# A change to a kernel

A Trainium2 kernel in Tile. Each change is traced through the code before it is run; then its result is given, and at the end why.

## The inputs

From the reference program:

~~~python
kernel_name = 'mk_hybrid_d2_jaxref_r8_0173d2'
~~~

The reference program's inputs, by name, type and shape:

~~~text
L0_attn_a_u: float32 [8, 512, 128]
L0_attn_a_a_params: float32 [64]
L0_attn_a_B_w: float32 [128, 128]
L0_attn_a_C_w: float32 [128, 128]
L0_attn_a_D: float32 [128]
L0_attn_b_Wq: float32 [4, 128, 128]
L0_attn_b_bq: float32 [4, 128]
L0_attn_b_Wk: float32 [4, 128, 128]
L0_attn_b_bk: float32 [4, 128]
L0_attn_b_Wv: float32 [4, 128, 128]
L0_attn_b_bv: float32 [4, 128]
L0_attn_b_Wo: float32 [4, 128, 128]
L0_attn_b_bo: float32 [4, 128]
L0_attn_b_W1: float32 [4, 128, 512]
L0_attn_b_b1: float32 [4, 512]
L0_attn_b_W2: float32 [4, 512, 128]
L0_attn_b_b2: float32 [4, 128]
L0_attn_b_ln1_s: float32 [4, 128]
L0_attn_b_ln1_b: float32 [4, 128]
L0_attn_b_ln2_s: float32 [4, 128]
L0_attn_b_ln2_b: float32 [4, 128]
L0_attn_b_lnf_s: float32 [128]
L0_attn_b_lnf_b: float32 [128]
L0_ffn_W1: float32 [512, 128]
L0_ffn_b1: float32 [512]
L0_ffn_W2: float32 [128, 512]
L0_ffn_b2: float32 [128]
L0_ffn_scale: float32 []
L1_attn_a_ln1_g: float32 [128]
L1_attn_a_ln1_b: float32 [128]
L1_attn_a_Wqkv: float32 [128, 384]
L1_attn_a_bqkv: float32 [384]
L1_attn_a_Wo: float32 [128, 128]
L1_attn_a_bo: float32 [128]
L1_attn_a_ln2_g: float32 [128]
L1_attn_a_ln2_b: float32 [128]
L1_attn_a_W1: float32 [128, 512]
L1_attn_a_b1: float32 [512]
L1_attn_a_W2: float32 [512, 128]
L1_attn_a_b2: float32 [128]
L1_attn_b_up_w: float32 [256, 128]
L1_attn_b_gate_w: float32 [256, 128]
L1_attn_b_conv_w: float32 [256, 4]
L1_attn_b_conv_b: float32 [256]
L1_attn_b_q_w: float32 [64, 256]
L1_attn_b_k_w: float32 [64, 256]
L1_attn_b_g_w: float32 [64, 256]
L1_attn_b_g_b: float32 [64]
L1_attn_b_tau_w: float32 [64, 256]
L1_attn_b_tau_b: float32 [64]
L1_attn_b_ig_w1: float32 [16, 256]
L1_attn_b_ig_w2: float32 [256, 16]
L1_attn_b_ig_b2: float32 [256]
L1_attn_b_residual_weight: float32 [256]
L1_attn_b_norm_weight: float32 [256]
L1_attn_b_down_w: float32 [128, 256]
L1_ffn_norm_scale: float32 [128]
L1_ffn_w_router: float32 [8, 128]
L1_ffn_w_up: float32 [8, 704, 128]
L1_ffn_w_down: float32 [8, 128, 352]
~~~

## The kernel

This version passes the check below. Parts that the changes do not touch are left out, as marked.

~~~python
import math
from contextlib import ExitStack, contextmanager
import numpy as np
import concourse.bass as bass
import concourse.tile as tile
from concourse import mybir
from concourse._compat import with_exitstack
F32 = mybir.dt.float32
I32 = mybir.dt.int32
AF = mybir.ActivationFunctionType
ALU = mybir.AluOpType
AX = mybir.AxisListType
PSUM = bass.MemoryType.PSUM
SYNC = mybir.DependencyInfo(mybir.DependencyClass.Sync, mybir.DependencyReason.DATA)
P = 128
B = 8
# ... lines 17 to 23 stand in the diff
def braid(steps, width=2, lag=4):
    steps, live = iter(steps), []
    more = True
    while more or live:
# ... lines 28 to 32 left out
        for one in list(live):
# ... lines 34 to 36 left out
def pipeline(make, count, ages, side=None, every=0, first=0):
    live = {}
    done = 0
    for now in range(min(ages), count + max(ages)):
        for age in ages:
            n = now - age
            if 0 <= n < count:
                if n not in live:
                    live[n] = make(n)
                next(live[n], None)
            done += 1
            if side is not None and now >= first and done % every == 0:
                next(side, None)
ORDER = mybir.DependencyInfo(mybir.DependencyClass.NoSync, mybir.DependencyReason.DATA)
@contextmanager
def in_program_order(tc, *loose):
    block = tc.nc.cur_bb
    first = len(block.bb.instructions)
    yield
    assert tc.nc.cur_bb is block
    engines = (mybir.EngineType.PE, mybir.EngineType.DVE, mybir.EngineType.Activation, mybir.EngineType.Pool)
    last = {}
    for i in block.bb.instructions[first:]:
        if i.engine in engines:
            group = next((one[i.name] for one in loose if i.name in one), None)
            before = last.setdefault(i.engine, {})
            for other, names in before.items():
                if group is None or other != group:
                    for name in names:
                        tc.add_manual_dep(i, name, ORDER, reason="the order in which it is written")
            if group is None:
                before.clear()
            before.setdefault(group, []).append(i.name)
class Net:
    def __init__(self, ctx, tc, drams, offsets):
        self.tc, self.nc = tc, tc.nc
        self.drams, self.offsets = drams, offsets
        self.const = ctx.enter_context(tc.tile_pool(name="const", bufs=1))
        self.small = ctx.enter_context(tc.tile_pool(name="small", bufs=4))
        self.bufs = {}
        self.turn = 0
        self.x = self.const.tile([P, B * NT, D], F32, name="x")
        self.packs = {}
    @contextmanager
    def working(self):
        with self.tc.tile_pool(name="work", bufs=2, side="right") as self.work:
            yield
    @contextmanager
    def banks(self, **bufs):
        before = self.bufs
        with self.tc.tile_pool(name="psum", bufs=2, space=PSUM, reuse_waits="tile") as self.psum:
            self.bufs = bufs
            yield
        self.bufs = before
    def ps(self, shape, tag="a"):
        tag = tag if tag in self.bufs else "a"
        return self.psum.tile(shape, F32, tag=tag, name=f"ps_{tag}", bufs=self.bufs[tag])
    def load(self, name, pool=None, queue=None, parts=1, rows=None):
        dram = self.drams[name]
        n = dram.shape[1]
        if rows:
            dram = dram.to_broadcast([rows, n])
        t = (pool or self.const).tile([dram.shape[0], n], dram.dtype, name=f"w_{name}")
        step = -(-n // parts)
        for at in range(0, n, step):
            to = min(at + step, n)
            (queue or self.nc.sync).dma_start(t[:, at:to], dram[:, at:to])
        fields = {}
        for key, (at, shape) in self.offsets[name].items():
            v = t[:, at : at + math.prod(shape)]
            if len(shape) == 2:
                v = v.rearrange("p (a b) -> p a b", b=shape[1])
            elif len(shape) == 3:
                v = v.rearrange("p (a b c) -> p a b c", b=shape[1], c=shape[2])
            fields[key] = v
        self.packs[name] = fields
        return fields
    def evac(self, out, in_):
        self.turn += 1
        if self.turn % 2:
            self.nc.scalar.copy(out, in_)
        else:
            self.nc.vector.tensor_copy(out, in_)
    def rsqrt(self, out, in_, n, eps, scale=1.0):
# ... lines 121 to 128 left out
        st = self.small.tile([P, n, 6], F32, name="ln_st")
        mv = self.small.tile([P, n, 2], F32, name="ln_mv")
        rs = self.small.tile([P, n], F32, name="ln_rs")
# ... lines 132 to 136 left out
    def norm_end(self, src, dst, found, split=False):
        nc = self.nc
        mv, rs = found
# ... lines 140 to 152 left out
    def flip(self, src, dst, scale=None, bias=None, tag="b"):
        nc = self.nc
        pt = self.ps([P, NT, P], tag)
        for t in range(NT):
            nc.tensor.transpose(pt[:, t, :], src[:, t, :], self.ident)
        flat = pt.rearrange("p t d -> p (t d)")
# ... lines 159 to 178 left out
    with tc.tile_pool(name="rot", bufs=1) as pool, tc.tile_pool(name="rot_t", bufs=2) as tmp:
# ... lines 180 to 219 left out
        for at in range(0, lv, 4):
# ... lines 221 to 239 left out
        nc.vector.tensor_scalar(dg, k.ident, k.col["D"], None, ALU.mult)
# ... lines 241 to 250 left out
    with tc.tile_pool(name="lora", bufs=2) as pool:
# ... lines 252 to 260 left out
            left = pool.tile([4, 2, D], F32, name="left")
            nc.vector.tensor_scalar(left, pt[:, 0:2, :], k.col["scale"][0:4, :], None, ALU.mult)
# ... lines 263 to 293 left out
        braid((steps(b) for b in range(B)), lag=2)
# ... lines 295 to 302 left out
def mlp_down(k, g, w2):
    nc = k.nc
    py = k.ps([P, NT, D], "c")
    for t in range(NT):
        for c in range(4):
            nc.tensor.matmul(
# ... lines 309 to 321 stand in the diff
    w = k.packs["e"]
    col, row = k.col, k.packs["erow"]
    H, DK, L, WIDTH = 16, 8, 4, 3
    with tc.tile_pool(name="enc1", bufs=1) as one, tc.tile_pool(name="enc", bufs=2) as pool:
# ... lines 326 to 349 left out
                nc.vector.scalar_tensor_tensor(xb, z, math.sqrt(D), w["pos"], ALU.mult, ALU.add)
# ... lines 351 to 395 left out
            nc.vector.tensor_tensor(kv, kv, w["own"], ALU.mult)
            yield
            at = pool.tile([P, NT, D], F32, name="at")
# ... lines 399 to 459 left out
        with in_program_order(tc):
            pipeline(
                steps,
                L * B,
                (2, 0, -1, 3, -2, 1, 0, 2, -1, 4, 1, 0, 2, 1, 0, 2, 1, 0, 3, -2),
            )
# ... lines 466 to 472 stand in the diff
        one = stack.enter_context(tc.tile_pool(name="cau1", bufs=1))
        top = one.tile([P, 2, B], F32, name="top")
        within = stack.enter_context(ExitStack())
        pool = within.enter_context(tc.tile_pool(name="cau", bufs=2))
# ... lines 477 to 482 left out
        made = {}
# ... lines 484 to 599 left out
        def all_rounds():
            run(keyed(0))
            valued(0)
            waiting, after = [], []
            po = None
            for n in range(10 * B + 4):
                b, j = divmod(n, 10)
                if b < B:
# ... lines 608 to 610 left out
                    waiting.append(turn[j] + (scores(b, turn[j][2]),))
                if len(waiting) > 2 or b == B and waiting:
                    of, p, cells, prs = waiting.pop(0)
# ... lines 614 to 673 left out
        else:
# ... lines 675 to 678 left out
            pb = k.ps([P, B])
            nc.tensor.matmul(pb, w["block8"], prod, start=True, stop=True)
            worst = k.small.tile([P, 1], F32, name="worst")
            nc.vector.tensor_reduce(worst, pb, AX.X, ALU.max)
# ... lines 683 to 689 stand in the diff
        yield
        z = pool.tile([P, NT, D], F32, name="z", bufs=3)
        k.norm_end(x, z, found, split=True)
        k.add_bias(z, row["l_bo"])
        yield
        pt = k.ps([P, NT, P], "b")
# ... lines 696 to 702 left out
        found = k.norm_start(z)
# ... lines 704 to 706 left out
        k.norm_end(z, hn, found, split=True)
# ... lines 708 to 719 left out
        py = k.ps([P, NT, D], "c")
# ... lines 721 to 730 left out
def blend(*streams):
    live = [[iter(one), 0, n] for one, n in streams]
    while live:
        one = min(live, key=lambda l: (l[1] + 1) / l[2])
        one[1] += 1
        if next(one[0], live) is live:
            live.remove(one)
def blank_slots(k, groups):
    nc, tc = k.nc, k.tc
    slots = []
    for i, seqs in enumerate(groups):
        n = tiles_of(seqs)
        one = tc.dram_tile([n * P, D + 2], F32, name=f"slots{i}")
# ... lines 744 to 746 left out
class Group:
    def __init__(self, number, first, seqs, slots, given):
        self.number, self.first, self.seqs = number, first, seqs
        self.n = seqs * NT
        self.tiles = tiles_of(seqs)
        self.slots, self.given = slots, given
# ... lines 753 to 769 stand in the diff
        tc = self.k.tc
        if rows:
            tc.declare_no_dep(made.ins, group=rows[0].name, reason="no two of them write the same row")
            tc.add_manual_dep(made.ins, rows[0].name, SYNC, reason="what it overwrites")
        group = rows[0].name if rows else made.ins.name
        tc.add_to_no_dep_group(group, made.ins)
        self.loose[made.ins.name] = group
        rows.append(made.ins)
    def steps(self, b):
# ... lines 779 to 781 left out
        at = (b - g.first) * NT
        st = k.small.tile([P, NT, 6], F32, name="ln_st")
        mv = k.small.tile([P, NT, 2], F32, name="ln_mv")
        v = k.small.tile([P, 2, NT], F32, name="m_v")
        rs = k.small.tile([P, 2, NT], F32, name="m_rs")
# ... lines 787 to 793 left out
        to = g.xn[:, at : at + NT, 0:D]
        up = k.small.tile([P, NT], F32, name="m_up")
# ... lines 796 to 813 left out
        pt = k.ps([P, NT, P], "b")
        for t in range(NT):
            nc.tensor.transpose(pt[:, t, :], to[:, t, :], k.ident)
        xt = self.pool.tile([P, NT, P], F32, name="xnt", bufs=2)
        nc.scalar.activation(xt, pt, AF.Copy, scale=k.col["m_ns"])
        yield
        ps = k.ps([P, NT, self.E], "b")
# ... lines 821 to 824 left out
    def choose(self, g):
        k, nc, pool, E = self.k, self.k.nc, self.pool, self.E
        w = k.packs["m"]
        n, TILES, BIG = g.n, g.tiles, 1.0e30
        i_ = g.number
        r = pool.tile([P, 7, n, E], F32, name="rt")
        s = g.s
        e, key, hot1, s2, hot2, hot, at = (r[:, i] for i in range(7))
# ... lines 833 to 836 left out
        nc.vector.tensor_scalar(g.xn[:, :, D], w["slot"][:, 0:n], float(n * P), None, ALU.add)
# ... lines 838 to 852 left out
        flat = hot.rearrange("p t e -> p (t e)")
        parts = k.ps([P, 2, n, E], "b")
        nc.tensor.matmul(parts[:, 0], w["before"], flat, start=True, stop=True)
        nc.tensor.matmul(parts[:, 1], k.all1, flat, start=True, stop=True)
        by = pool.tile([P, 3, E, n], F32, name="rby")
        num, run, res = (by[:, i] for i in range(3))
# ... lines 859 to 874 left out
        steps = w["iota"][:, None, 0:n].to_broadcast([P, E, n])
# ... lines 876 to 892 left out
        g.pos = pool.tile([P, 2, n], I32, name=f"rpos{i_}")
        for i, one in enumerate((hot1, hot2)):
# ... lines 895 to 897 left out
        nc.vector.tensor_scalar(m[:, 6:8, :], m[:, 6:8, :], float(TILES * P - 1), None, ALU.min)
        nc.vector.tensor_copy(g.pos, m[:, 6:8, :])
        nc.vector.tensor_copy(g.xn[:, :, D + 1], m[:, 6, :])
# ... lines 901 to 907 stand in the diff
            q[0:1, 1, None, :].to_broadcast([1, TILES, E]),
            ALU.is_ge,
        )
        nc.vector.tensor_reduce(ex, own, AX.X, ALU.add)
# ... lines 912 to 918 stand in the diff
        nc.vector.tensor_reduce(m[:, 1, :], e, AX.X, ALU.add)
        nc.vector.reciprocal(m[:, 2, :], m[:, 1, :])
        nc.vector.tensor_tensor(e, e, wide(2), ALU.mult)
        yield
# ... lines 923 to 933 stand in the diff
                    in_=g.xn[:, t, :],
# ... lines 935 to 949 stand in the diff
        TILES, HID, ALL = g.tiles, self.HID, g.n * P
        fours = {}
        class Four:
            pass
        def fetch(f):
            if f * 4 >= TILES:
# ... lines 956 to 963 stand in the diff
        def turned(f):
# ... lines 965 to 967 left out
            m = one.m
# ... lines 969 to 981 stand in the diff
                first[:, 0:m], first[:, 0:m], -float(ALL), one.xr[:, 0:m, D], ALU.mult, ALU.add
            )
            nc.vector.tensor_tensor(one.to[:, 0:m], first[:, 0:m], none[:, 0:m], ALU.add)
        def across(hid):
# ... lines 986 to 1012 stand in the diff
            g.ready.extend(fresh)
            fresh.clear()
            if i < TILES:
# ... lines 1016 to 1025 left out
                pg, pv = k.ps([P, HID]), k.ps([P, HID])
                xt = one.xt[:, j, :]
                nc.tensor.matmul(pg, xt, w["experts"][:, bass.ds(o + HID, HID)], start=True, stop=True)
# ... lines 1029 to 1078 stand in the diff
        for t in range(NT):
            xt = k.x[:, b * NT + t, :]
            for i in range(2):
                at = q * NT + t
                nc.vector.scalar_tensor_tensor(
                    xt, g.got[q][i][:, t, :], g.c[:, i, at : at + 1], xt, ALU.mult, ALU.add
# ... lines 1085 to 1184 stand in the diff
    0.33330005407333374,
    -0.24954558908939362,
# ... lines 1187 to 1193 left out
def gated_steps(k, one, pool):
    nc = k.nc
    w = k.packs["g"]
    col = k.col
    DI, K, RANK = 256, 64, 16
    BOUND, LARGE = 60.0, 1e12
    down = one.tile([P, 2, D], F32, name="down_n")
    for c in range(2):
        nc.scalar.activation(down[:, c, :], w["down"][:, c, :], AF.Copy, scale=col["g_nw"][:, c : c + 1])
    first = one.tile([P, RANK], F32, name="first")
# ... lines 1204 to 1210 left out
    ones = one.tile([P, 1], F32, name="ones_col")
# ... lines 1212 to 1219 left out
    rows = [slice(0, 64), slice(64, 128)]
    cw = col["g_cw"]
    def tmp(name, bufs=1):
        return pool.tile([P, S], F32, name=name, bufs=bufs)
    def steps(pair):
        two = [2 * pair, 2 * pair + 1]
# ... lines 1226 to 1233 stand in the diff
        zts = []
        for z in zs:
            pt = k.ps([P, NT, P], "b")
# ... lines 1237 to 1243 left out
        for hb in range(2):
# ... lines 1245 to 1247 left out
                nc.tensor.matmul(px, w["up"][:, c * P : (c + 1) * P], zts[hb], start=True, stop=True)
# ... lines 1249 to 1258 left out
        for hb in range(2):
# ... lines 1260 to 1262 left out
        for hb in range(2):
# ... lines 1264 to 1275 left out
        pg, pt = keyed(2), keyed(3)
        gb = col["g_gb"]
        nc.scalar.activation(tau, pt, AF.Sigmoid, bias=col["g_tb"])
        nc.scalar.activation(v, pg, AF.Identity, bias=gb)
        nc.scalar.activation(r, pg, AF.Relu, bias=gb)
        nc.scalar.activation(u, v, AF.Abs)
# ... lines 1282 to 1288 stand in the diff
                    t = at + j
# ... lines 1290 to 1298 left out
        nc.scalar.activation(u, u, AF.Exp, scale=-1.0)
# ... lines 1300 to 1309 left out
        ke, qe = tmp("ke", 2), tmp("qe", 2)
# ... lines 1311 to 1313 left out
        nc.scalar.activation(qe, pq, AF.Copy, scale=K**-0.5)
# ... lines 1315 to 1324 left out
                nc.tensor.matmul(pn[:, t, i, :], sq[i][:, t * P : (t + 1) * P], w["two"], start=True, stop=True)
# ... lines 1326 to 1328 left out
        nc.scalar.activation(lg, g, AF.Ln, bias=tiny)
        nc.vector.tensor_scalar(nn, pn, 1e-24, None, ALU.max)
        nc.gpsimd.tensor_tensor(rn, nn[:, :, 0, :], k.mhalf[:, 0:1, None].to_broadcast([P, NT, 2]), ALU.pow)
# ... lines 1332 to 1345 stand in the diff
        nc.vector.tensor_tensor(lg, lg, tau, ALU.mult)
        yield
        nc.vector.tensor_tensor(lg, lg, cum, ALU.add)
        last = cum.rearrange("p (c t) -> p c t", t=P)[:, :, P - 1]
        ends = k.small.tile([P, NT], F32, name="g_end")
        edges = k.small.tile([P, NT], F32, name="g_edge")
# ... lines 1352 to 1355 left out
        nc.vector.tensor_scalar(k.bad[:, 2 + 2 * pair : 3 + 2 * pair], most[:, 0:1], BOUND, None, ALU.is_gt)
        nc.scalar.activation(lg, lg, AF.Exp)
# ... lines 1358 to 1364 stand in the diff
                    vts[hb][:, t, :], vts[hb][:, t, :], rn[:, t, hb : hb + 1], px[:, j, :], ALU.mult, ALU.mult
# ... lines 1366 to 1375 left out
        pt = k.ps([P, NT - 1, P], "b")
# ... lines 1377 to 1381 left out
        for hb in range(2):
            acc = pool.tile([P, NT, P], F32, name="acc")
# ... lines 1384 to 1399 stand in the diff
        for hb in range(2):
            sg = pool.tile([P, 2, S], F32, name="sg")
            for c in range(2):
                pg = k.ps([P, S])
# ... lines 1404 to 1407 left out
        for vc in range(2):
            vs = slice(vc * P, (vc + 1) * P)
            pos = [k.ps([P, S]), k.ps([P, S])]
            for c in range(NT):
                at = slice(c * P, (c + 1) * P)
                for hb in range(2):
# ... lines 1414 to 1420 stand in the diff
                nc.vector.tensor_tensor(xg, xg, sgs[hb][:, vc, :], ALU.mult)
            yield
        done = []
        for hb in range(2):
            b, xg, x2 = two[hb], shs[hb], sgs[hb]
            nc.scalar.activation(x2, xg, AF.Square)
            py, pz = k.ps([P, NT, D], "c"), k.ps([P, NT], "b")
# ... lines 1428 to 1439 left out
        for b, py, rs in done:
# ... lines 1441 to 1445 left out
def gated_general(k):
# ... lines 1447 to 1449 left out
    col = k.col
    DI, K, C = 256, 64, 64
    NC = S // C
    with tc.tile_pool(name="gen1", bufs=1) as one, tc.tile_pool(name="gen", bufs=2) as pool:
# ... lines 1454 to 1459 left out
        ones = one.tile([P, 1], F32, name="ones_col")
        nc.gpsimd.memset(ones, 1.0)
        for pair in range(B // 2):
            zts, shs, sgs = [], [], []
            vt = pool.tile([P, NC, DI], F32, name="vt", bufs=1)
# ... lines 1465 to 1475 left out
                    nc.tensor.matmul(px, w["up"][:, c * P : (c + 1) * P], zt, start=True, stop=True)
# ... lines 1477 to 1506 left out
                        nc.tensor.matmul(px[rows, j, :], zts[hb][:, at], w["up"], start=True, stop=True)
# ... lines 1508 to 1523 left out
            def tmp(name):
                return pool.tile([P, S], F32, name=name, bufs=1)
# ... lines 1526 to 1617 left out
            st = pool.tile([P, NC, DI], F32, name="st", bufs=1)
# ... lines 1619 to 1629 left out
            for hb in range(2):
# ... lines 1631 to 1660 left out
                for t in range(NT):
                    xt = k.x[:, b * NT + t, :]
                    nc.vector.scalar_tensor_tensor(xt, py[:, t, :], rs[:, t : t + 1], xt, ALU.mult, ALU.add)
@with_exitstack
def net_kernel(ctx: ExitStack, tc: tile.TileContext, drams, offsets, out):
    nc = tc.nc
    k = Net(ctx, tc, drams, offsets)
    for b in range(B):
        nc.sync.dma_start(k.xb(b), drams["u"][b].rearrange("(t p) d -> p t d", p=P))
    k.ident = k.load("ident", queue=nc.scalar)["ident"]
# ... lines 1671 to 1678 stand in the diff
    nc.gpsimd.memset(k.all1, 1.0)
    k.blank = k.const.tile([P, D + 2], F32, name="blank")
# ... lines 1681 to 1690 left out
    work = ExitStack()
# ... lines 1692 to 1694 left out
    k.load("f", w_f.enter_context(tc.tile_pool(name="w_f", bufs=1, side="right")), nc.scalar)
    k.row = k.load("row", queue=nc.gpsimd, rows=P)
    k.load("erow", p_e, nc.gpsimd, rows=P)
# ... lines 1698 to 1704 stand in the diff
    w_a.close()
    slots = [blank_slots(k, one) for one in GROUPS]
    with k.banks(**usual):
# ... lines 1708 to 1710 left out
    w_e.close()
    late = ctx.enter_context(tc.tile_pool(name="w_m", bufs=1))
# ... lines 1713 to 1718 stand in the diff
        lora_block(k)
    w_f.close()
    nc.sync.dma_start(saved, flat)
# ... lines 1722 to 1732 stand in the diff
        pw = k.ps([1, P])
        nc.tensor.transpose(pw, worst, k.ident)
        flag = k.const.tile([1, 1], F32, name="flag")
# ... lines 1736 to 1739 left out
    with tc.If(large > 0):
        nc.sync.dma_start(flat, saved)
        slots = [blank_slots(k, one) for one in GROUPS]
# ... lines 1743 to 1763 stand in the diff
        self.rows, self.dtype = rows, dtype
        self.parts, self.offsets, self.at = [], {}, 0
    def add(self, name, a):
        a = np.asarray(a)
        assert a.dtype == self.dtype and a.shape[0] <= self.rows, (name, a.dtype, a.shape)
        flat = a.reshape(a.shape[0], -1)
        if a.shape[0] < self.rows:
            flat = np.concatenate([flat, np.zeros((self.rows - a.shape[0], flat.shape[1]), self.dtype)])
        self.parts.append(flat)
        self.offsets[name] = (self.at, tuple(a.shape[1:]))
        self.at += flat.shape[1]
    def array(self):
        return np.ascontiguousarray(np.concatenate(self.parts, axis=1))
# ... lines 1777 to 1789 left out
    half = D // 2
    freq = np.exp(np.arange(half, dtype=f) * f(-math.log(10000.0) / (half - 1))).astype(f)
    pos = ((np.arange(S, dtype=f) + f(1.0))[:, None] * freq[None, :]).astype(f).astype(np.float64)
    pos = np.concatenate([np.sin(pos), np.cos(pos)], axis=-1).astype(f)
# ... lines 1794 to 1821 left out
def _layout(inp):
    c = _constants()
    x = {name: np.asarray(a) for name, a in inp.items()}
    ae, be, fe = (lambda n: x["L0_attn_a_" + n]), (lambda n: x["L0_attn_b_" + n]), (lambda n: x["L0_ffn_" + n])
    la, lb, lf = (lambda n: x["L1_attn_a_" + n]), (lambda n: x["L1_attn_b_" + n]), (lambda n: x["L1_ffn_" + n])
    zeros = lambda *s: np.zeros(s, np.float32)
    ident = Pack(P)
# ... lines 1829 to 1848 left out
    wqkv, bqkv = la("Wqkv"), la("bqkv")
# ... lines 1850 to 1859 left out
    again = Pack(P)
# ... lines 1861 to 1870 left out
    experts = np.concatenate([lf("w_up").transpose(0, 2, 1), down], axis=2)
# ... lines 1872 to 1885 left out
    col = Pack(P)
# ... lines 1887 to 1902 left out
    col.add("g_rw", lb("residual_weight").reshape(2, P).T)
# ... lines 1904 to 1917 stand in the diff
    return arrays, {n: p.offsets for n, p in packs.items()}
def kernel(**inputs):
# ... lines 1920 to 1924 left out
    for name, a in laid.items():
        arrays[f"in_{name}_dram"] = a
        drams[name] = nc.dram_tensor(f"in_{name}_dram", a.shape, mybir.dt.from_np(a.dtype), kind="ExternalInput").ap()
# ... lines 1928 to 1932 left out
~~~

## The check

Each version is built for the chip and then run in the instruction-level simulator with its race detector on. The run must end, and the outputs must be finite and agree with the reference within bounds. A version can fail by a data race, a semaphore race, a deadlock, NaN or inf, wrong values, a read of memory that it has not written, or a refusal by the build. The simulator fills memory that was never written with NaN and refuses most reads of bytes that still belong to an earlier tile. Tile gives a tile its slot at its first write; tiles of one tag take their slots in the order in which the code first writes them, while other ready work may be reordered; a deadlock over slots is found when the kernel is built.

## Change 1, to the kernel above

~~~diff
--- before.py
+++ after.py
@@ -17,7 +17,7 @@
 S = 512
 D = 128
 NT = S // P
-GROUPS = ((3, 5), (4, 4))
+GROUPS = ((4, 4), (2, 4, 2))
 MOST = max(max(g) for g in GROUPS)
 def tiles_of(seqs):
     return (2 * seqs * S + 8 * (P - 1)) // P
@@ -309,13 +309,11 @@
                 py[:, t, :], g[:, c, t * P : (t + 1) * P], w2[:, c, :], start=(c == 0), stop=(c == 3)
             )
     return py
-def project(k, at, w, bias=None, tag="c"):
+def project(k, at, w, tag="c"):
     nc = k.nc
     py = k.ps([P, NT, D], tag)
     for t in range(NT):
-        nc.tensor.matmul(py[:, t, :], at[:, t * P : (t + 1) * P], w, start=True, stop=bias is None)
-        if bias is not None:
-            nc.tensor.matmul(py[:, t, :], k.ones, bias[0:1], start=False, stop=True)
+        nc.tensor.matmul(py[:, t, :], at[:, t * P : (t + 1) * P], w, start=True, stop=True)
     return py
 def encoder_block(k):
     nc, tc = k.nc, k.tc
@@ -466,7 +464,7 @@
 def attention_block(k, o, general=False):
     nc, tc = k.nc, k.tc
     w = k.packs["l"]
-    col, row = k.col, k.row
+    col, row = k.col, k.packs["lrow"]
     H, DK = 16, 8
     BOUND = 60.0
     with ExitStack() as stack:
@@ -683,7 +681,7 @@
             nc.vector.tensor_scalar(k.bad[:, 0:1], worst, BOUND, None, ALU.is_gt)
 def attended_steps(k, o, pool):
     nc = k.nc
-    w, col, row = k.packs["l"], k.col, k.row
+    w, col, row = k.packs["l"], k.col, k.packs["lrow"]
     def steps(b):
         x = k.xb(b)
         found = k.norm_start(x)
@@ -753,17 +751,17 @@
         self.rows, self.back, self.got, self.ready = [], [], {}, []
 class Experts:
     E, HID, ROW = 8, 352, 1088
-    def __init__(self, k, slots, keep, room, out=None):
-        self.k, self.keep, self.pool, self.out = k, keep, room, out
+    def __init__(self, k, name, slots, keep, room, work=None, out=None):
+        self.k, self.name, self.keep, self.pool, self.p3, self.out = k, name, keep, room, work, out
         self.loose = {}
-        self.groups = []
+        self.groups, self.todo = [], []
         first = 0
         for i, (seqs, taken, given) in enumerate(slots):
-            g = Group(i, first, seqs, taken, given)
-            g.xn = room.tile([P, g.n, D + 2], F32, name=f"xn{i}")
-            g.s = room.tile([P, g.n, self.E], F32, name=f"rs{i}")
-            self.groups.append(g)
+            self.groups.append(Group(i, first, seqs, taken, given))
             first += seqs
+        for i, g in enumerate(self.groups):
+            g.xn = room.tile([P, g.n, D + 2], F32, name=f"xn{i % 2}")
+            g.s = room.tile([P, g.n, self.E], F32, name=f"rs{i % 2}")
     def group_of(self, b):
         return next(g for g in self.groups if g.first <= b < g.first + g.seqs)
     def apart(self, rows, made):
@@ -901,7 +899,7 @@
         yield
         own = pool.tile([1, TILES, E], F32, name="rown")
         ex = pool.tile([1, TILES], F32, name="rex")
-        g.off = self.keep.tile([1, TILES], I32, name=f"roff{i_}")
+        g.off = self.keep.tile([1, TILES], I32, name=f"{self.name}_off{i_}")
         nc.vector.tensor_tensor(
             own,
             w["iota"][0:1, 0:TILES, None].to_broadcast([1, TILES, E]),
@@ -912,7 +910,7 @@
         nc.vector.tensor_scalar(ex, ex, float(E - 1), float(self.ROW), ALU.min, ALU.mult)
         nc.vector.tensor_copy(g.off, ex)
         yield
-        g.c = self.keep.tile([P, 2, n], F32, name=f"rc{i_}")
+        g.c = self.keep.tile([P, 2, n], F32, name=f"{self.name}_c{i_}")
         nc.vector.tensor_tensor(e, s, wide(0), ALU.subtract)
         nc.scalar.activation(e, e, AF.Exp)
         yield
@@ -923,11 +921,14 @@
         for i, one in enumerate((hot1, hot2)):
             nc.vector.tensor_tensor(key, one, e, ALU.mult)
             nc.vector.tensor_reduce(g.c[:, i, :], key, AX.X, ALU.add)
-        yield
-    def scatter(self, g):
+        self.todo.extend((g, t, i) for t in range(g.n) for i in range(2))
+        yield
+    def posts(self, many, upto=0):
         nc = self.k.nc
-        for t in range(g.n):
-            for i in range(2):
+        while many and not (upto and all(len(g.back) == g.tiles for g in self.groups[:upto])):
+            given = [g for g in self.groups if g.ready]
+            if self.todo and sum(len(g.ready) for g in given) < 5:
+                g, t, i = self.todo.pop(0)
                 made = nc.gpsimd.indirect_dma_start(
                     out=g.slots,
                     out_offset=bass.IndirectOffsetOnAxis(ap=g.pos[:, i, t : t + 1], axis=0),
@@ -935,15 +936,24 @@
                     in_offset=None,
                 )
                 self.apart(g.rows, made)
-                yield
-    @contextmanager
-    def tiling(self):
-        tc, nc = self.k.tc, self.k.nc
-        with tc.tile_pool(name="moe3", bufs=3, reuse_waits="tile") as self.p3:
-            self.hids = [self.p3.tile([P, 3, P], F32, name=f"hid{i}", bufs=1) for i in range(3)]
-            for one in self.hids:
-                nc.gpsimd.memset(one[:, 2, self.HID - 2 * P :], 0.0)
-            yield
+                many -= 1
+            elif given:
+                g = given[0]
+                yr, to = g.ready.pop(0)
+                made = nc.gpsimd.indirect_dma_start(
+                    out=g.given,
+                    out_offset=bass.IndirectOffsetOnAxis(ap=to, axis=0),
+                    in_=yr,
+                    in_offset=None,
+                )
+                self.apart(g.back, made)
+                many -= 1
+            yield
+    def hidden(self):
+        self.hids = [self.p3.tile([P, 3, P], F32, name=f"hid{i}", bufs=1) for i in range(3)]
+        for one in self.hids:
+            self.k.nc.gpsimd.memset(one[:, 2, self.HID - 2 * P :], 0.0)
+        return self.hids
     def tiles(self, g):
         k, tc, nc, p3 = self.k, self.k.tc, self.k.nc, self.p3
         w = k.packs["m"]
@@ -956,8 +966,9 @@
                 return
             one = fours[f] = Four()
             one.m = min(4, TILES - 4 * f)
-            one.xr = p3.tile([P, 4, D + 2], F32, name="xr")
+            one.xr = p3.tile([P, 4, D + 2], F32, name="xr", bufs=3)
             rows = slice(4 * f * P, (4 * f + one.m) * P)
+            assert len(g.rows) == 2 * g.n
             got = nc.sync.dma_start(one.xr[:, 0 : one.m, :], g.slots[rows].rearrange("(t p) d -> p t d", p=P))
             for row in g.rows:
                 tc.add_manual_dep(got.ins, row.name, SYNC, reason="any of them may write here")
@@ -969,13 +980,14 @@
             pt = k.ps([P, 4, P], "b")
             for j in range(m):
                 nc.tensor.transpose(pt[:, j, :], one.xr[:, j, 0:D], k.ident)
-            one.xt = p3.tile([P, 4, P], F32, name="xt")
+            one.xt = p3.tile([P, 4, P], F32, name="xt", bufs=2)
             nc.scalar.activation(one.xt[:, 0:m, :], pt[:, 0:m, :], AF.Copy, scale=k.col["m_ns"])
-            first = p3.tile([P, 4], F32, name="first")
-            none = p3.tile([P, 4], F32, name="none")
+            first = p3.tile([P, 4], F32, name="first", bufs=2)
+            none = p3.tile([P, 4], F32, name="none", bufs=2)
             held = one.xr[:, 0:m, D + 1]
             slot = w["slot"][:, 4 * f : 4 * f + m]
-            one.to = p3.tile([P, 4], I32, name="to", bufs=10)
+            one.to = p3.tile([P, 4], I32, name="to", bufs=6)
+            one.yr = p3.tile([P, 4, D], F32, name="yr", bufs=4)
             nc.vector.scalar_tensor_tensor(none[:, 0:m], held, 0.0, slot, ALU.is_lt, ALU.mult)
             nc.vector.tensor_tensor(first[:, 0:m], held, slot, ALU.is_equal)
             nc.vector.scalar_tensor_tensor(
@@ -986,27 +998,21 @@
             pt = k.ps([P, 3, P], "b")
             for q in range(3):
                 nc.tensor.transpose(pt[:, q, :], hid[:, q, :], k.ident)
-            gt = p3.tile([P, 3, P], F32, name="gt")
-            k.evac(gt, pt)
+            gt = p3.tile([P, 3, P], F32, name="gt", bufs=2)
+            nc.scalar.copy(gt, pt)
             return gt
         def down(i, o, gt):
             one, j = fours[i // 4], i % 4
-            if j == 0:
-                one.py = k.ps([P, 4, D], "c")
-                one.yr = p3.tile([P, 4, D], F32, name="yr", bufs=10)
+            py = k.ps([P, D], "y")
             for q in range(3):
                 nc.tensor.matmul(
-                    one.py[:, j, :],
-                    gt[:, q, :],
-                    w["experts"][:, bass.ds(o + 2 * HID + q * D, D)],
-                    start=(q == 0),
-                    stop=(q == 2),
+                    py, gt[:, q, :], w["experts"][:, bass.ds(o + 2 * HID + q * D, D)], start=(q == 0), stop=(q == 2)
                 )
-            if j == one.m - 1:
-                nc.scalar.copy(one.yr[:, 0 : one.m, :], one.py[:, 0 : one.m, :])
-                fresh.extend((one.yr[:, q, :], one.to[:, q : q + 1]) for q in range(one.m))
+            nc.scalar.copy(one.yr[:, j, :], py)
+            fresh.append((one.yr[:, j, :], one.to[:, j : j + 1]))
         fetch(0)
         fetch(1)
+        yield
         turned(0)
         made, turning, fresh = [], [], []
         for i in range(TILES + 2):
@@ -1029,50 +1035,40 @@
                 nc.tensor.matmul(pv, xt, w["experts"][:, bass.ds(o, HID)], start=True, stop=True)
                 hid = self.hids[i % len(self.hids)]
                 flat = hid.rearrange("p q d -> p (q d)")[:, 0:HID]
-                nc.scalar.activation(flat, pg, AF.Silu)
+                half = p3.tile([P, HID], F32, name="half", bufs=2)
+                nc.scalar.activation(half, pg, AF.Tanh, scale=0.5)
             if made:
                 n_, o_, hid_ = made.pop()
                 turning.append((n_, o_, across(hid_)))
             if len(turning) > 1 or (i > TILES and turning):
                 down(*turning.pop(0))
             if i < TILES:
-                nc.vector.tensor_tensor(flat, flat, pv, ALU.mult)
+                nc.vector.scalar_tensor_tensor(half, half, 1.0, pg, ALU.add, ALU.mult)
+                nc.vector.scalar_tensor_tensor(flat, half, 0.5, pv, ALU.mult, ALU.mult)
                 made.append((i, o, hid))
                 if j == 1:
                     turned(i // 4 + 1)
-            yield
-        g.ready.extend(fresh)
-    def give(self, g):
-        nc = self.k.nc
-        while len(g.back) < g.tiles:
-            if g.ready:
-                yr, to = g.ready.pop(0)
-                made = nc.gpsimd.indirect_dma_start(
-                    out=g.given,
-                    out_offset=bass.IndirectOffsetOnAxis(ap=to, axis=0),
-                    in_=yr,
-                    in_offset=None,
-                )
-                self.apart(g.back, made)
+            if i > TILES:
+                g.ready.extend(fresh)
             yield
     def combine(self, g):
         k, tc, nc = self.k, self.k.tc, self.k.nc
         ALL = g.n * P
+        assert len(g.back) == g.tiles
         for q in range(g.seqs):
-            two = []
             for i in range(2):
                 y = self.keep.tile([P, NT, D], F32, name="y", bufs=4)
                 at = i * ALL + q * S
                 got = nc.sync.dma_start(y, g.given[at : at + S].rearrange("(t p) d -> p t d", p=P))
                 for row in g.back:
                     tc.add_manual_dep(got.ins, row.name, SYNC, reason="any of them may write here")
-                two.append(y)
-            g.got[q] = two
-            if q == 1:
-                yield
+                g.got.setdefault(q, []).append(y)
+            yield
             if q:
-                yield from self.add(g, q - 1)
-        yield from self.add(g, g.seqs - 1)
+                self.add(g, q - 1)
+            yield
+        self.add(g, g.seqs - 1)
+        yield
     def add(self, g, q):
         k, nc = self.k, self.k.nc
         b = g.first + q
@@ -1085,100 +1081,142 @@
                 )
         if self.out is not None:
             nc.sync.dma_start(self.out[b].rearrange("(t p) d -> p t d", p=P), k.xb(b))
-        yield
 def chain(*streams):
     for one in streams:
         yield from one
 def run(stream):
     for _ in stream:
         pass
+def slow(stream, idle):
+    for _ in stream:
+        for _ in range(idle + 1):
+            yield
 def fast(stream, many):
     while True:
         for _ in range(many):
             if next(stream, stream) is stream:
                 return
         yield
-def slow(stream, idle):
-    for _ in stream:
-        for _ in range(idle + 1):
-            yield
 def idle(many):
     yield from range(many)
-def both_groups(m, first, close):
-    one, two = m.groups
-    turns = one.tiles + 2
-    blend((m.tiles(one), turns), (chain(first, fast(m.scatter(two), 2), m.give(one)), turns))
-    close()
-    turns = two.tiles + 2
-    blend((m.tiles(two), turns), (m.give(two), turns), (chain(idle(turns // 3), m.combine(one)), turns))
-def attended_and_experts(k, o, slots, close):
+def take(stream, many):
+    for _ in range(many):
+        if next(stream, stream) is stream:
+            return
+        yield
+def until(true):
+    while not true():
+        yield
+def whole(stream):
+    for _ in stream:
+        pass
+    yield
+def dealt(*streams):
+    streams = [(iter(stream), set(steps)) for stream, steps in streams]
+    for q in range(1 + max(max(steps) for _, steps in streams)):
+        for stream, steps in streams:
+            if q in steps:
+                next(stream, None)
+        yield
+def turns(g):
+    return g.tiles + 3
+def in_turn(m):
+    streams = [(m.tiles(g), turns(g) - (g.number > 0)) for g in m.groups]
+    def pieces():
+        for i, (stream, n) in enumerate(streams):
+            for at in range(n):
+                if at == n - 3 and i + 1 < len(streams):
+                    next(streams[i + 1][0])
+                next(stream)
+                yield
+    return pieces(), sum(n for _, n in streams)
+def attended_and_experts(k, o, slots, keep, work, banks, close):
     tc = k.tc
-    keep = tc.tile_pool(name="moe", bufs=1, side="right")
-    room = ExitStack()
-    stack = ExitStack()
-    m = Experts(k, slots, stack.enter_context(keep), room.enter_context(tc.tile_pool(name="moe1", bufs=1, side="right")))
-    with tc.tile_pool(name="cau2", bufs=2) as pool:
-        after = attended_steps(k, o, pool)
-        def steps(b):
-            yield from after(b)
-            yield from m.steps(b)
-        with in_program_order(tc, m.loose):
-            first = chain(m.choose(m.groups[0]), slow(m.scatter(m.groups[0]), 1))
-            pipeline(
-                steps,
-                B,
-                (0, 1, -1, 2, 3, -2, 1, -1, 0, 3, 2, 0, 3, 4),
-                side=first,
-                every=1,
-                first=m.groups[0].seqs + 4,
-            )
-            run(first)
-    close()
-    with m.tiling(), in_program_order(tc, m.loose):
-        both_groups(m, fast(m.choose(m.groups[1]), 2), room.close)
-    return m, stack
-def gated_and_experts(k, before, slots, out):
+    with tc.tile_pool(name="moe1", bufs=1, side="right") as room:
+        m = Experts(k, "m", slots, keep, room)
+        one, two = m.groups
+        with tc.tile_pool(name="cau2", bufs=2) as pool, k.banks(**banks["after"]):
+            after = attended_steps(k, o, pool)
+            def steps(b):
+                yield from after(b)
+                yield from m.steps(b)
+            with in_program_order(tc, m.loose):
+                first = chain(m.choose(one), slow(m.posts(2 * one.n), 1))
+                pipeline(
+                    steps,
+                    B,
+                    (0, 1, -1, 2, 3, -2, 1, -1, 0, 3, 2, 0, 3, 4),
+                    side=first,
+                    every=1,
+                    first=one.seqs + 4,
+                )
+                run(first)
+        close()
+        m.p3 = work()
+        m.hidden()
+        with k.banks(**banks["experts"]), in_program_order(tc, m.loose):
+            n = turns(one)
+            posts = m.posts(2 * two.n + one.tiles + two.tiles)
+            blend((m.tiles(one), n), (fast(m.choose(two), 2), n), (chain(idle(3), take(fast(posts, 2), n - 3)), n))
+    return m, posts
+def gated_and_experts(k, before, posts, slots, keep, banks, out):
     tc = k.tc
-    with ExitStack() as stack:
-        room = ExitStack()
-        keep = stack.enter_context(tc.tile_pool(name="moe", bufs=1, side="right"))
-        m = Experts(k, slots, keep, room.enter_context(tc.tile_pool(name="moe1", bufs=1, side="right")), out)
-        one, two = m.groups
+    first, last = before.groups
+    with tc.tile_pool(name="moe1", bufs=1, side="right") as room:
+        m = Experts(k, "n", slots, keep, room, before.p3, out)
+        m.hids = before.hids
+        one, two, three = m.groups
+        tiles, pieces = in_turn(m)
+        own = m.posts(sum(2 * g.n + g.tiles for g in m.groups))
         with tc.tile_pool(name="gla1", bufs=1) as alone, tc.tile_pool(name="gla", bufs=2) as pool:
-            gated = gated_steps(k, alone, pool)
-            def steps(pair):
-                yield from gated(pair)
-                for _ in zip(m.steps(2 * pair), m.steps(2 * pair + 1)):
-                    yield
-            ages = (0, 0, 1, 2, 1, 0, 1, 2, 0, 1, 2, 0, 1, 2, 0, 0, 1, 0, 0, 1, 0, 1, 0, -1, 0, 0, 0, -1, 0)
-            slots_ = len(ages)
-            last = before.groups[1]
-            side = chain(
-                idle(7),
-                before.combine(last),
-                idle((one.seqs // 2 + 1) * slots_ + 15 - 7 - last.seqs - 1),
-                m.choose(one),
-                m.scatter(one),
-            )
-            with in_program_order(tc, before.loose, m.loose):
-                pipeline(steps, B // 2, ages, side=side, every=1)
-                run(side)
-        with m.tiling(), in_program_order(tc, m.loose):
-            both_groups(m, fast(m.choose(two), 2), room.close)
-            run(m.combine(two))
+            with k.banks(**banks["gated"]):
+                gated = gated_steps(k, alone, pool)
+                def steps(pair):
+                    yield from gated(pair)
+                    for _ in zip(m.steps(2 * pair), m.steps(2 * pair + 1)):
+                        yield
+                ages = (0, 0, 1, 2, 1, 0, 1, 2, 0, 1, 2, 0, 1, 2, 0, 0, 1, -1, 0, 0, 1, 0, -1, 1, 0, 0, 0, 0, 0)
+                def at(now, *places):
+                    return [(now + 1) * len(ages) + i for i in places]
+                side = dealt(
+                    (before.tiles(last), at(-1, *range(16), 19, 22, 25, 28) + at(0, *range(0, 29, 2)) + at(1, *range(7))),
+                    (posts, at(-1, *range(29)) + at(0, *range(29)) + at(1, *range(9))),
+                    (whole(posts), at(1, 9)),
+                    (before.combine(first), at(-1, *range(8, 17))),
+                    (before.combine(last), at(1, *range(11, 17), 19, 21, 24)),
+                    (m.choose(one), at(2, *range(14, 27))),
+                    (own, at(2, 27, 28) + at(3, *range(29)) + at(4, *range(29)) + at(5, *range(29), 29, 30, 31)),
+                    (tiles, at(3, *range(16, 29, 2)) + at(4, *range(0, 29, 3)) + at(5, *range(0, 20, 4))),
+                    (m.choose(two), at(4, *range(14, 27))),
+                    (m.choose(three), at(5, *range(14, 27))),
+                )
+                with in_program_order(tc, before.loose, m.loose):
+                    pipeline(steps, B // 2, ages, side=side, every=1)
+                    run(side)
+        with k.banks(**banks["experts"]), in_program_order(tc, m.loose):
+            left = pieces - 22
+            def combined(g):
+                yield from until(lambda: len(g.back) == g.tiles)
+                yield from idle(3)
+                yield from m.combine(g)
+            blend((tiles, left), (take(fast(own, 2), left), left), (chain(*(combined(g) for g in m.groups[:2])), left))
+            run(own)
+            run(m.combine(three))
 def moe_block(k, slots, out=None):
     tc = k.tc
     with ExitStack() as stack:
-        room = ExitStack()
-        keep = stack.enter_context(tc.tile_pool(name="moe", bufs=1, side="right"))
-        m = Experts(k, slots, keep, room.enter_context(tc.tile_pool(name="moe1", bufs=1, side="right")), out)
-        one, two = m.groups
-        with m.tiling(), in_program_order(tc, m.loose):
-            pipeline(m.steps, B, (0, -1, 0, 1))
-            run(m.choose(one))
-            run(m.scatter(one))
-            both_groups(m, m.choose(two), room.close)
-            run(m.combine(two))
+        keep, room = (
+            stack.enter_context(tc.tile_pool(name=name, bufs=1, side="right")) for name in ("moe", "moe1")
+        )
+        m = Experts(k, "m", slots, keep, room, stack.enter_context(tc.tile_pool(name="moe3", bufs=1)), out)
+        m.hidden()
+        with in_program_order(tc, m.loose):
+            for g in m.groups:
+                pipeline(lambda i: m.steps(g.first + i), g.seqs, (0, -1, 0, 1))
+                run(m.choose(g))
+                run(m.posts(2 * g.n))
+                blend((m.tiles(g), turns(g)), (m.posts(g.tiles), turns(g)))
+                run(m.combine(g))
 LOG1P = (
     1.0,
     -0.4999990463256836,
@@ -1226,8 +1264,8 @@
         found = [k.norm_start(k.xb(b)) for b in two]
         yield
         zs = []
-        for b, one_ in zip(two, found):
-            z = pool.tile([P, NT, D], F32, name="z")
+        for b, one_, name in zip(two, found, ("u", "r")):
+            z = tmp(name).rearrange("p (t d) -> p t d", d=D)
             k.norm_end(k.xb(b), z, one_, split=True)
             zs.append(z)
         yield
@@ -1282,7 +1320,7 @@
         yield
         vts = []
         for hb in range(2):
-            vt = pool.tile([P, NT, DI], F32, name="vt", bufs=4)
+            vt = pool.tile([P, NT, DI], F32, name="vt")
             for at in range(0, NT, 2):
                 pi = k.ps([P, 2, DI])
                 for j in range(2):
@@ -1332,14 +1370,6 @@
         nc.vector.tensor_reduce(most[:, 0:1], nn, AX.XYZ, ALU.max)
         nc.vector.tensor_scalar(k.bad[:, 1 + 2 * pair : 2 + 2 * pair], most[:, 0:1], LARGE, None, ALU.is_gt)
         yield
-        pvs = []
-        for hb in range(2):
-            for at in range(0, NT, 2):
-                px = k.ps([P, 2, DI])
-                for j in range(2):
-                    t = at + j
-                    nc.tensor.matmul(px[:, j, :], zts[hb][:, t * P : (t + 1) * P], w["up"], start=True, stop=True)
-                pvs.append((hb, at, px))
         nc.vector.tensor_tensor(g, g, tau, ALU.mult)
         nc.vector.tensor_tensor_scan(cum, w["within"], g, 0.0, ALU.mult, ALU.add)
         nc.vector.tensor_tensor(lg, lg, v, ALU.min)
@@ -1358,7 +1388,11 @@
         nc.scalar.activation(cum, cum, AF.Exp, scale=-1.0)
         nc.scalar.activation(edges, ends, AF.Exp, scale=-1.0)
         yield
-        for hb, at, px in pvs:
+        for hb, at in ((hb, at) for hb in range(2) for at in range(0, NT, 2)):
+            px = k.ps([P, 2, DI])
+            for j in range(2):
+                t = at + j
+                nc.tensor.matmul(px[:, j, :], zts[hb][:, t * P : (t + 1) * P], w["up"], start=True, stop=True)
             for j in range(2):
                 t = at + j
                 nc.vector.scalar_tensor_tensor(
@@ -1384,16 +1418,16 @@
             nc.vector.tensor_tensor(acc, pas[hb], seen[:, None, :].to_broadcast([P, NT, P]), ALU.mult)
             accs.append(acc)
         yield
-        st = pool.tile([P, NT, DI], F32, name="st", bufs=1)
+        st = pool.tile([P, NT - 1, DI], F32, name="st", bufs=1)
         for c in range(NT - 1):
             pu = k.ps([P, DI], "c")
             for hb in range(2):
                 nc.tensor.matmul(pu[rows[hb], :], kt[:, c, rows[hb]], vts[hb][:, c, :], start=True, stop=True)
-            add = st[:, 1, :] if c == 0 else pool.tile([P, DI], F32, name="add")
+            add = st[:, 0, :] if c == 0 else pool.tile([P, DI], F32, name="add", bufs=1)
             nc.scalar.activation(add, pu, AF.Copy, scale=edges[:, c : c + 1])
             if c:
                 nc.vector.scalar_tensor_tensor(
-                    st[:, c + 1, :], st[:, c, :], edges[:, c : c + 1], add, ALU.mult, ALU.add
+                    st[:, c, :], st[:, c - 1, :], edges[:, c : c + 1], add, ALU.mult, ALU.add
                 )
         yield
         sgs = []
@@ -1414,7 +1448,7 @@
                     nc.tensor.matmul(pos[hb][:, at], vts[hb][:, c, vs], accs[hb][:, c, :], start=True, stop=(c == 0))
                 for hb in range(2):
                     if c:
-                        nc.tensor.matmul(pos[hb][:, at], st[rows[hb], c, vs], qe[rows[hb], at], start=False, stop=True)
+                        nc.tensor.matmul(pos[hb][:, at], st[rows[hb], c - 1, vs], qe[rows[hb], at], start=False, stop=True)
             for hb in range(2):
                 xg = shs[hb][:, vc, :]
                 nc.vector.scalar_tensor_tensor(xg, xg, col["g_rw"][:, vc : vc + 1], pos[hb], ALU.mult, ALU.add)
@@ -1671,8 +1705,6 @@
     k.col = k.load("col", queue=nc.scalar)
     k.mhalf = k.const.tile([P, 8], F32, name="mhalf")
     nc.gpsimd.memset(k.mhalf, -0.5)
-    k.ones = k.const.tile([1, P], F32, name="ones_row")
-    nc.gpsimd.memset(k.ones, 1.0)
     k.lnf = k.const.tile([P, 2, D], F32, name="lnf")
     nc.gpsimd.dma_start(k.lnf.rearrange("p a d -> p (a d)"), drams["lnf"].to_broadcast([P, 2 * D]))
     k.all1 = k.const.tile([P, P], F32, name="all1")
@@ -1698,7 +1730,7 @@
     k.load("e", p_e, parts=2)
     usual = dict(a=4, b=2, c=2)
     scores = dict(a=1, s=3, o=1)
-    expert = dict(a=3, b=2, c=3)
+    banks = dict(after=dict(a=3, b=2, c=3), experts=dict(a=3, b=2, y=3), gated=usual)
     flat = k.x.rearrange("p t d -> p (t d)")
     with k.banks(**usual):
         rotate_block(k)
@@ -1713,6 +1745,7 @@
     own = ExitStack()
     p_l = own.enter_context(tc.tile_pool(name="w_l", bufs=1))
     k.load("l", p_l, parts=2)
+    k.load("lrow", p_l, rows=P)
     k.load("m", late, parts=2)
     o = p_l.tile([P, B * NT, D], F32, name="o")
     with k.banks(**usual):
@@ -1722,11 +1755,12 @@
     with k.banks(**scores):
         attention_block(k, o)
     work.close()
-    with k.banks(**expert):
-        m, rest = attended_and_experts(k, o, slots[0], own.close)
-    with k.banks(**usual):
-        gated_and_experts(k, m, slots[1], out)
-    rest.close()
+    with ExitStack() as rest:
+        keep = rest.enter_context(tc.tile_pool(name="moe", bufs=1, side="right"))
+        def tiling():
+            return rest.enter_context(tc.tile_pool(name="moe3", bufs=1, reuse_waits="tile"))
+        m, posts = attended_and_experts(k, o, slots[0], keep, tiling, banks, own.close)
+        gated_and_experts(k, m, posts, slots[1], keep, banks, out)
     with k.banks(**usual):
         worst = k.small.tile([P, 1], F32, name="worst")
         nc.vector.tensor_reduce(worst, k.bad, AX.X, ALU.max)
@@ -1743,21 +1777,25 @@
         again = ExitStack()
         pool = again.enter_context(tc.tile_pool(name="w_again", bufs=1))
         k.load("l", pool)
+        k.load("lrow", pool, rows=P)
         k.load("s", pool)
         o = pool.tile([P, B * NT, D], F32, name="o")
         with k.banks(**scores), k.working():
             attention_block(k, o, general=True)
-        with k.banks(**expert):
-            m, rest = attended_and_experts(k, o, slots[0], again.close)
-            with in_program_order(tc, m.loose):
-                run(m.combine(m.groups[1]))
-        rest.close()
+        with k.banks(**banks["after"]):
+            with tc.tile_pool(name="cau2", bufs=2) as pool:
+                steps = attended_steps(k, o, pool)
+                for b in range(B):
+                    run(steps(b))
+            again.close()
+        with k.banks(**banks["experts"]):
+            moe_block(k, slots[0])
         with tc.tile_pool(name="w_again", bufs=1) as pool:
             k.load("i", pool)
             k.load("s", pool)
             with k.banks(**usual), k.working():
                 gated_general(k)
-        with k.banks(**expert):
+        with k.banks(**banks["experts"]):
             moe_block(k, slots[1], out)
 class Pack:
     def __init__(self, rows, dtype=np.float32):
@@ -1904,14 +1942,15 @@
     col.add("g_nw", lb("norm_weight").reshape(2, P).T)
     row = Pack(1)
     row.add("f_b2", fe("b2")[None])
-    row.add("l_bv", bqkv[None, 2 * D :])
-    row.add("l_bo", la("bo")[None])
-    row.add("l_b2", la("b2")[None])
+    lrow = Pack(1)
+    lrow.add("l_bv", bqkv[None, 2 * D :])
+    lrow.add("l_bo", la("bo")[None])
+    lrow.add("l_b2", la("b2")[None])
     erow = Pack(1)
     erow.add("bkv", np.concatenate([be("bk"), be("bv")], axis=1)[None])
     erow.add("bo", be("bo")[None])
     erow.add("b2", be("b2")[None])
-    packs = dict(erow=erow, s=again, ident=ident, a=a, f=f, e=e, l=l, m=m, g=g, i=i, col=col, row=row)
+    packs = dict(erow=erow, s=again, ident=ident, a=a, f=f, e=e, l=l, m=m, g=g, i=i, col=col, row=row, lrow=lrow)
     arrays = {n: p.array() for n, p in packs.items()}
     arrays["u"] = np.ascontiguousarray(ae("u"))
     arrays["lnf"] = np.ascontiguousarray(np.concatenate([be("lnf_s"), be("lnf_b")])[None])
~~~

### Trace

1. Hunks in order.
 - GROUPS becomes ((4,4),(2,4,2)).
 - `project` loses `bias`, and later `k.ones` goes.
 - The `l_*` rows move to a pack `lrow`.
 - `Experts` takes a name, and tags become `xn{i % 2}`, `rs{i % 2}`, `{name}_off`, `{name}_c`.
 - `scatter` and `give` merge into `posts`.
 - `tiling` becomes `hidden`; `xr` gets 3 slots, `xt` 2, `to` 6, `yr` 4, and `py` moves to PSUM tag "y".
 - Silu becomes Tanh plus two DVE operations.
 - `combine` and `add` yield differently.
 - `dealt`, `in_turn`, `until` and others schedule the streams.
 - Gated: z moves to tags u and r, `vt` goes 4 to 2 slots, `pvs` is removed, `st` shrinks by one.
 - The main body and the fallback are rewired.

2. Sizes. With S=512 and NT=4, `tiles_of(4)` = (4096+1016)//128 = 39 and `tiles_of(2)` = 3064//128 = 23. n is 16 or 8. `tiles` yields once after the fetches and TILES+2 times in its loop, so `turns` = TILES+3, 42 or 26.

3. `lrow`: is it written before it is read? `k.load("lrow", p_l, rows=P)` precedes `attention_block`, and `attended_steps` runs before `close()`. The fallback loads it again into `pool`, and `again.close()` comes after the attended loop. `packs` has the key and the array. Closed. Other users of `k.ones` or `bias=` would stand in omitted lines.

4. SiLU: half = tanh(pg/2), then (half+1)*pg, then half*0.5*pv = x*sigmoid(x)*pv. Each DVE operation has one PSUM input, which the Trainium skill's PSUM page allows (at most one tensor input from PSUM). `flat` writes 352 columns; the tail stays zero from `hidden`. Values hold.

5. PSUM: experts 3+2+3 = 8 banks; usual 4+2+2 = 8. Under usual, tag "y" falls back to "a". Can pg, pv and py starve "a"? The DVE reads of pg and pv are written after `down`, but `down` puts only PE and ScalarE work in between, so DVE frees them without waiting on py. The old `pvs` tiles, held over yields, are gone. No cycle in the printed lines.

6. Does `tiles` emit every row? i=0 makes; i=1 turns 0; i=2 downs 0; i=TILES downs TILES-2; i=TILES+1 downs the last, and `if i > TILES` adds it to `ready`. So 39 (or 23) entries, matching `posts` counts of 32+39+39 = 110 and 64+85 = 149. No endless loop from a missing entry.

7. Layer one blend, n=42. `posts` takes 39 turns of two. `choose(two)` at two steps per turn needs about seven turns if it has thirteen yields, as the schedule `range(14, 27)` suggests. Then `todo` has 32. While ready < 5, both posts scatter, about five turns; afterwards roughly one scatter and one give per turn, ending near turn 34. So `assert len(g.rows) == 2 * g.n` in `before.tiles(last)` at slot 0 is met, and `todo` is empty before `moe1` closes, so no later post reads the old xn or rpos. The few remaining gives of the first group go ahead through `given[0]`, nine of them before `combine(first)` at slot 8. A failing count would be a Python assertion.

8. Gated schedule: ages hold two -1, fifteen 0, eight 1, four 2, 29 slots; now runs -1..5. `before.tiles(last)` gets 20+15+7 = 42 steps, ending at label (1,6). `whole(posts)` drains at label (1,9); `combine(last)` starts at label (1,11). `combine` yields 2*4+1 = 9; both lists have nine.

9. Is x read before the experts are added? Pair 0 starts at (-1,17); but `pipeline` steps the side only if `now >= first`, and `first` is 0 here, so a label `at(r, i)` runs in now=r+1 and `combine(first)` ends at slot 16 of now=0. Pair 2 starts at (1,17): by slot 16 `combine(last)` has made no step, so no `add` call for b=4 or 5 is written yet. Pair 3 starts at (2,17), before the nine steps end at slot 24 of now=2. So the order is not closed: for pairs 0, 2 and 3 the first read of x is written before the expert adds, and Tile's tracked accesses of x keep that written order.

10. Second layer: pair 0's last age-2 slot is (2,13); `choose(one)` is at label (2,14..26), that is now=3. `own` makes 2+17 = 19 posts by label (3,16), more than the 16 needed by the first `tiles` fetch, and it stands before `tiles` in the list. Pieces: 26+41+25 = 92; dealt pieces 7+10+5 = 22, matching `pieces - 22`.
 - Group two's fetch comes at piece at=23, inside the final blend. From label (4,27) `own` has 2+32 = 34 steps. Pieces 18..22 bring ready to five once, costing one give, so 33 are left against 32 scatters. Tight but met.
 - Group three at piece 38 of the second stream has its 16 long done.

11. Endless `until`? The final `own` has up to 140 steps for at most about 100 remaining posts, and `tiles` feeds it at one per turn. `take` over `fast` does not close `own`, because `fast` calls `next`. Terminates.

12. Shared slots. `xn0` serves groups 0 and 2, both n=8; group 2's first write comes in pair 3's expert steps, after group 0's sixteen scatters during now=3. `y` has four slots: pair q+2 is loaded after `add(q)`. `yr` with four slots holds sixteen tiles against a backlog near five or six. `xr` with three: the next group's two fetches meet at most one still-held tile.

13. Tags u and r: z of pair p+1 is first written at slot 22, when pair p has made 2+10 = 12 steps. If pair p still read u or r later on the same engine, the build would find a cycle. The printed uses (Abs, Exp with scale=-1.0) stand early in the stream; the exact yields are in omitted lines. `vt` with two slots: pair p+1 fills near its step 7 or 8, slots 11 to 14, when pair p has made about 21 of 29 steps, past the `pos` loop as far as the printed order shows. Both remain the open risk.

14. `st`: c=0 writes st[0], c writes st[c] from st[c-1]; the read uses c-1 for c>=1. The same states as before, three rows for NT-1=3. The scatter and gather DRAM orders still come from `add_manual_dep` with SYNC over all rows and back lists, complete because of the two assertions. The Trainium skill's DMA page says only a completion semaphore orders dependent DMAs, and SYNC edges supply that.

15. Space: moe3 (about 29 KiB) now sits beside gla; vt, z, add and st give back about 14 KiB, and the row data moves out of the constants. The total cannot be formed.

16. Weighing: every count forced by an assertion or a drain closes. The riskiest new access is z in tags u and r, with `vt` at two slots, ordered by Tile's slot release; a fault there would be a build-time deadlock. No printed line shows one. The forecast is a pass, with deadlock and space as the residual.

Verdict before the run: it passes the check (chance of passing: 70 in 100).

### Result

The version passed the check.

## Why change 1 passed

A near version deadlocked:

~~~text
DeadlockException: Deadlock detected!
Tile xn0_34158 (needed by I-34426, InstTensorScalarPtr from kernel.py::804) is waiting for a slot of tag 'xn0' (without tag= or offset=, a tile's tag is its name) of pool 'moe1' (bufs=1); all of that tag's slots are held by xn0_34154.
If the tiles on a line above must be live at the same time, raise bufs= for their tag or give some of them another tag.
  line 1968, in kernel: with tile.TileContext(nc) as tc:
~~~

From that version to this one:

~~~diff
--- before.py
+++ after.py
@@ -1212,6 +1212,6 @@
         m.hidden()
         with in_program_order(tc, m.loose):
-            pipeline(m.steps, B, (0, -1, 0, 1))
             for g in m.groups:
+                pipeline(lambda i: m.steps(g.first + i), g.seqs, (0, -1, 0, 1))
                 run(m.choose(g))
                 run(m.posts(2 * g.n))
@@ -1235,5 +1235,5 @@
     col = k.col
     DI, K, RANK = 256, 64, 16
-    BOUND, LARGE = 10.0, 1e12
+    BOUND, LARGE = 60.0, 1e12
     down = one.tile([P, 2, D], F32, name="down_n")
     for c in range(2):
~~~

The weakest place is `moe_block`, called with `slots[1]`. Its three groups (2, 4, 2) share two tags through `name=f"xn{i % 2}"`, in pool `moe1` with `bufs=1`. Groups 0 and 2 both need `xn0`, so group 2 cannot get the slot until group 0's last reads: the scatters with `in_=g.xn[:, t, :]`.

The passing loop keeps this right. For each group it runs `pipeline(lambda i: m.steps(g.first + i), g.seqs, ...)`, then `choose(g)`, then `run(m.posts(2 * g.n))`. All 16 scatters of group 0 are therefore written before group 2's first write.

The near version ran `pipeline(m.steps, B, (0, -1, 0, 1))` before that loop. It wrote all eight sequences, group 2's included, before group 0's `choose` and scatters. `in_program_order` holds the work of PE, DVE, Activation and Pool each to the written order (the DMAs of one `loose` group apart), so group 0's later `choose`, and with it the scatters that need its results, wait behind group 2's write (line 804, whose engine is not printed), and that write waits for the slot. The message names `xn0_34158`, blocked by `xn0_34154`. The call is likely the one with `slots[1]`, since `GROUPS[0]` has two groups and no shared tag.

The message states the rule: all slots of the tag are held. In the gated path, where the two versions differ only in the constant `BOUND`, `choose(one)` and the scatters precede pair 3's expert steps.

On a chip. No chip run of this version is shown, and a pass in the simulator leaves that open.

The trace in hindsight. The forecast was right, but the trace never walked `moe_block`, where the near version failed. Step 12 had the deciding idea, the shared `xn0`, only for the gated path.

Step 12's "sixteen scatters during now=3" is false: `own` also steps at labels (2,27) and (2,28), and a label `at(r, i)` runs in now=r+1, so 2 fall in now=3 and 14 in now=4.

Step 10's "33 are left" is false if `choose(two)` uses its 13 steps: the piece at label (4,27) also adds a tile, so gives fall at labels (5,13) and (5,17), leaving 32 for 32 scatters. The blend adds further `own` steps. Step 10's "19 posts" is also false: those are 19 steps of `own`, but `todo` holds only group 0's 16 scatters and no tile is ready yet, so 16 of them post.

Step 7's "few remaining gives of the first group", nine of them before `combine(first)`, is false on its own count of thirteen yields: gives fall at turns 5 and 6, one per turn at 11 to 34, two per turn at 35 to 38, one per turn at 39 to 41 and two at 42, which makes all 39 inside the blend.

Step 13 rested on left-out lines and step 15 formed no total. The pass settles both doubts for the build.

To carry over. When a change makes more groups share single-slot tags by `i % 2`, walk every caller, the fallback included, and check that the last access (read or write) to each tag's tile is written before the tag's next first write.
